# A change to a kernel

A Trainium2 kernel in raw Bass. Each change is traced through the code before it is run; then its result is given, and at the end why.

## The inputs

From the reference program:

~~~python
kernel_name = 'mk_dlrm_tower_d1_rec_r8_fc60b7'
~~~

The reference program's inputs, by name, type and shape:

~~~text
dense_ctx: float32 [512, 16]
ids: int32 [512, 39]
tbl_0: float32 [1250, 16]
tbl_1: float32 [1000, 16]
tbl_2: float32 [1250, 16]
tbl_3: float32 [125000, 16]
tbl_4: float32 [1250, 16]
tbl_5: float32 [1000, 16]
tbl_6: float32 [12500, 16]
tbl_7: float32 [1000, 16]
tbl_8: float32 [12500, 16]
tbl_9: float32 [1000, 16]
tbl_10: float32 [1250, 16]
tbl_11: float32 [1250, 16]
tbl_12: float32 [1000, 16]
tbl_13: float32 [1000, 16]
tbl_14: float32 [125000, 16]
tbl_15: float32 [1250, 16]
tbl_16: float32 [1250, 16]
tbl_17: float32 [1000, 16]
tbl_18: float32 [1250, 16]
tbl_19: float32 [1250, 16]
tbl_20: float32 [1000, 16]
tbl_21: float32 [1250, 16]
tbl_22: float32 [12500, 16]
tbl_23: float32 [125000, 16]
tbl_24: float32 [125000, 16]
tbl_25: float32 [1250, 16]
tbl_26: float32 [1000, 16]
tbl_27: float32 [1000, 16]
tbl_28: float32 [125000, 16]
tbl_29: float32 [125000, 16]
tbl_30: float32 [1000, 16]
tbl_31: float32 [12500, 16]
tbl_32: float32 [125000, 16]
tbl_33: float32 [12500, 16]
tbl_34: float32 [1250, 16]
tbl_35: float32 [1000, 16]
tbl_36: float32 [12500, 16]
tbl_37: float32 [125000, 16]
tbl_38: float32 [12500, 16]
W_top1: float32 [272, 512]
b_top1: float32 [512]
W_top2: float32 [512, 256]
b_top2: float32 [256]
W_top3: float32 [256, 1]
L0_rec_W0: float32 [1521, 128]
L0_rec_W1: float32 [2496, 128]
L0_rec_W2: float32 [2496, 128]
L0_rec_b0: float32 [128]
L0_rec_b1: float32 [128]
L0_rec_b2: float32 [128]
~~~

## The kernel

This version passes the check below.

~~~python
from contextlib import ExitStack
from itertools import cycle
import concourse.bass as bass
import concourse.mybir as mybir
F32 = mybir.dt.float32
F32R = mybir.dt.float32r
I32 = mybir.dt.int32
ALU = mybir.AluOpType
ACT = mybir.ActivationFunctionType
AX_X = mybir.AxisListType.X
P = 128
F = 39
D = 16
B = 512
CB = 32
CN = CB * D
CHUNKS = B // CB
PAIRS = CHUNKS // 2
HALF = 64
L = 128
OFFS = 20
J0 = 3
R0 = J0 * F
T0 = -(-OFFS // J0)
R0_LAST = (OFFS - J0 * (T0 - 1)) * F
T1 = -(-F // 2)
G = 4
H = 2
NG1 = -(-T1 // G)
K0 = -(-T0 // H)
XROWS = 59
NG = 10
GF = P // CB
DOUBLE = 2
C_RING = 4
HL_RING = 2
BY_POOL = 1
TOP = 512
TOP2 = 256
DENSE = 16
def build(nc, table, ids, bases, w0a, w0b, w1s, w1f, w2s, w2f, biases, denseT, wt1, bt1, wt2, bt2, wt3, out):
    ctx = ExitStack()
    with ctx:
        def sb(name, shape, dt=F32):
            return ctx.enter_context(nc.sbuf_tensor(name, shape, dt))
        def bank(name):
            return ctx.enter_context(nc.psum_tensor(name, [P, CN], F32))
        def sem(name):
            return ctx.enter_context(nc.semaphore(name))
        xT = [nc.dram_tensor(f"xT{q}", [XROWS, CN], F32, kind="Internal") for q in range(2)]
        ids_sb = sb("ids_sb", [P, CHUNKS * NG], I32)
        bases_sb = sb("bases_sb", [P, NG], I32)
        rows_sb = sb("rows_sb", [P, 2, NG], I32)
        emb = sb("emb", [P, 2, NG, D])
        xa = sb("xa", [R0, CN])
        xb = sb("xb", [R0, T0, CN])
        xrep = sb("xrep", [P, NG1 + DOUBLE, G, CN])
        zf = sb("zf", [P, C_RING, H, CN])
        hl = sb("hl", [P, HL_RING, 2, H, CN], F32R)
        z0 = sb("z0", [R0, 2, H, CN])
        hl0 = sb("hl0", [R0, K0, 2, H, CN], F32R)
        zb = sb("zb", [P, H, CN])
        hlb = sb("hlb", [P, 2, H, CN], F32R)
        w0_sb = sb("w0_sb", [R0, 2, T0, L], F32R)
        w1_sb = sb("w1_sb", [P, 2, NG1, H, L], F32R)
        w2_sb = sb("w2_sb", [P, 2, NG1, H, L], F32R)
        w1f_sb = sb("w1f_sb", [P, NG1, H, L])
        w2f_sb = sb("w2f_sb", [P, NG1, H, L])
        bias_sb = sb("bias_sb", [P, 3])
        direct01 = sb("direct01", [P, 2, CN])
        direct2 = sb("direct2", [P, CN])
        sums01 = sb("sums01", [P, B])
        sums2 = sb("sums2", [P, B])
        wt3_sb = sb("wt3_sb", [P, TOP2 // P])
        bt1_sb = sb("bt1_sb", [P, TOP // P])
        bt2_sb = sb("bt2_sb", [P, TOP2 // P])
        zf_flat = zf[:].rearrange("p r h n -> p (r h n)")
        NW = NG1 * H * L
        w1_in_sb = zf_flat[:, 0:NW]
        w2_in_sb = zf_flat[:, NW:2 * NW]
        w0f = zf_flat[0:R0, 2 * NW:2 * NW + T0 * L]
        w0_in1 = z0[:, 1].rearrange("p h n -> p (h n)")[:, 0:T0 * L]
        w0f_tiles = w0f.rearrange("p (t l) -> p t l", l=L)
        z_first = [z0[:, 0], z0[:, 1], zb[0:R0], zf[0:R0, 0]]
        xr = [xrep[:, n].rearrange("p g n -> p (g n)") for n in range(DOUBLE)]
        wt1_sb = xr[0][:, 0:2 * TOP].rearrange("p (k m) -> p k m", m=TOP)
        wt2_sb = xr[0][:, 2 * TOP:2 * TOP + TOP // P * TOP2].rearrange("p (k m) -> p k m", m=TOP2)
        wt1d_sb = xr[1][0:DENSE, 0:TOP]
        dense_sb = xr[1][0:DENSE, TOP:TOP + B]
        top1 = zf_flat[:, 0:TOP // P * B].rearrange("p (m b) -> p m b", b=B)
        top2 = zf_flat[:, TOP // P * B:(TOP + TOP2) // P * B].rearrange("p (m b) -> p m b", b=B)
        y_sb = zf_flat[0:1, (TOP + TOP2) // P * B:((TOP + TOP2) // P + 1) * B]
        w_whole = [w0f, w1_in_sb, w2_in_sb]
        w_parts = [[w0_sb[:, s].rearrange("p t l -> p (t l)") for s in range(2)]]
        w_parts += [[w[:, s].rearrange("p g h l -> p (g h l)") for s in range(2)] for w in (w1_sb, w2_sb)]
        acc = [bank("acc0"), bank("acc1")]
        h1 = bank("h1")
        h2 = bank("h2")
        zs = ctx.enter_context(nc.psum_tensor("zs", [P, 2, H, CN], F32))
        ids_in = sem("ids_in")
        small_in = sem("small_in")
        w0_in = sem("w0_in")
        w12_in = sem("w12_in")
        top_in = sem("top_in")
        top_small_in = sem("top_small_in")
        w_step = sem("w_step")
        w_hi = sem("w_hi")
        rows_ready = sem("rows_ready")
        gathers_begun = sem("gathers_begun")
        copies_begun = sem("copies_begun")
        gathered = [sem(f"gathered{q}") for q in range(2)]
        xT_written = [sem(f"xT_written{q}") for q in range(2)]
        x0_loaded = sem("x0_loaded")
        xrep_loaded = [sem(f"xrep_loaded{g}") for g in range(NG1 + DOUBLE)]
        zf_made = sem("zf_made")
        zf_free = sem("zf_free")
        zs_made = sem("zs_made")
        hi_made = sem("hi_made")
        lo_made = sem("lo_made")
        hl_free = sem("hl_free")
        z0_made = sem("z0_made")
        hi0_made = sem("hi0_made")
        lo0_made = sem("lo0_made")
        hl0_free = sem("hl0_free")
        zb_made = sem("zb_made")
        hib_made = sem("hib_made")
        lob_made = sem("lob_made")
        hlb_free = sem("hlb_free")
        h1_ready = sem("h1_ready")
        h2_ready = sem("h2_ready")
        direct01_ready = sem("direct01_ready")
        direct2_ready = sem("direct2_ready")
        sums01_done = sem("sums01_done")
        sums2_done = sem("sums2_done")
        top_done = sem("top_done")
        top_relu = sem("top_relu")
        y_done = sem("y_done")
        y_out = sem("y_out")
        block = ctx.enter_context(nc.Block())
        def group(layer, c, g):
            return c * (2 * NG1) + ((layer - 1) * NG1 + g)
        def split_group(layer, c, g):
            return c * (2 * (NG1 - 1)) + ((layer - 1) * (NG1 - 1) + g - (1 if g > BY_POOL else 0))
        def pool_group(layer, c):
            return c * 2 + (layer - 1)
        def over_pairs(eng, pair):
            pair(0, True, False)
            with eng.Fori(1, PAIRS - 1) as i:
                pair(i, False, False)
            pair(PAIRS - 1, False, True)
        def known(c, *values):
            return isinstance(c, int) and c in values
        def xrep_slot(q, g):
            return q * DOUBLE + g if g < DOUBLE else g + DOUBLE
        def tiles0(k):
            return min(H, T0 - H * k)
        def product0(eng, k, dst):
            n = tiles0(k)
            eng.tensor_tensor(dst[:, 0:n, :], xb[:, H * k:H * k + n, :],
                              xa[:].unsqueeze(1).to_broadcast([R0, n, CN]), ALU.mult).then_inc(z0_made, 1)
        def rest0(eng, c, k):
            n = tiles0(k)
            eng.wait_ge(hi0_made, (c - 1) * K0 + (k + 1))
            eng.tensor_tensor(hl0[:, k, 1, 0:n, :], z0[:, k % 2, 0:n, :], hl0[:, k, 0, 0:n, :].bitcast(F32),
                              ALU.subtract).then_inc(lo0_made, 1)
        @block.sync
        def _(sp):
            sp.dma_start(ids_sb[:], ids).then_inc(ids_in, 16)
            sp.dma_start(bases_sb[:], bases).then_inc(ids_in, 16)
            sp.dma_start(bias_sb[:], biases).then_inc(small_in, 16)
            sp.dma_start(w0f, w0a.rearrange("p t l -> p (t l)")).then_inc(w0_in, 16)
            sp.dma_start(w0_in1, w0b.rearrange("p t l -> p (t l)")).then_inc(w0_in, 16)
            sp.dma_start(w1_in_sb, w1s).then_inc(w12_in, 16)
            sp.dma_start(w2_in_sb, w2s).then_inc(w12_in, 16)
            sp.dma_start(w1f_sb[:].rearrange("p g h l -> p (g h l)"), w1f).then_inc(w12_in, 16)
            sp.dma_start(w2f_sb[:].rearrange("p g h l -> p (g h l)"), w2f).then_inc(w12_in, 16)
            sp.dma_start(wt3_sb[:], wt3).then_inc(top_small_in, 16)
            sp.dma_start(bt1_sb[:], bt1).then_inc(top_small_in, 16)
            sp.dma_start(bt2_sb[:], bt2).then_inc(top_small_in, 16)
            def transpose_x(i, q):
                sp.wait_ge(gathered[q], (i + 1) * (NG * 16))
                sp.sem_inc(copies_begun, 1)
                if not known(i, 0):
                    sp.wait_ge(x0_loaded, (i * 2 + q - 1) * (2 * J0 * 16))
                    sp.sem_inc(copies_begun, 1)
                    for g in range(NG1):
                        sp.wait_ge(xrep_loaded[xrep_slot(q, g)], (i if g < DOUBLE else i * 2 + q - 1) * 32)
                        sp.sem_inc(copies_begun, 1)
                for row0, n0, n1, parts in ((0, 0, NG - 1, P), (0, NG - 1, NG, (F - GF * (NG - 1)) * CB),
                                            (F, 0, (XROWS - F) // GF, P)):
                    dst = bass.AP(tensor=xT[q], offset=(row0 + GF * n0) * CN,
                                  ap=[[D, parts], [GF * CN, n1 - n0], [1, D]])
                    sp.dma_start(dst, emb[0:parts, q, n0:n1, :]).then_inc(xT_written[q], 16)
                sp.wait_ge(xT_written[q], (i + 1) * (3 * 16))
                sp.sem_inc(copies_begun, 1)
            def load_x0(i, q):
                c = i * 2 + q
                if not known(c, 0):
                    sp.wait_ge(z0_made, c * K0)
                for j in range(J0):
                    rows = slice(j * F, (j + 1) * F)
                    sp.dma_start(xa[rows, :], xT[q].ap()[0:F, :]).then_inc(x0_loaded, 16)
                    window = bass.AP(tensor=xT[q], offset=j * CN, ap=[[CN, F], [J0 * CN, T0], [1, CN]])
                    sp.dma_start(xb[rows, :, :], window).then_inc(x0_loaded, 16)
            def load_xrep(i, q, groups):
                c = i * 2 + q
                for g in groups:
                    back = 2 if g < DOUBLE else 1
                    if not (isinstance(c, int) and c < back):
                        if g == BY_POOL:
                            sp.wait_ge(zb_made, pool_group(2, c - back) + 1)
                        else:
                            sp.wait_ge(zs_made, split_group(2, c - back, g) + 1)
                    for a in range(2):
                        src = bass.AP(tensor=xT[q], offset=(2 * G * g + a) * CN,
                                      ap=[[0, HALF], [2 * CN, G], [1, CN]])
                        slot = xrep_slot(q, g)
                        sp.dma_start(xrep[a * HALF:(a + 1) * HALF, slot, :, :], src).then_inc(xrep_loaded[slot], 16)
            early, late = range(DOUBLE), range(DOUBLE, NG1)
            transpose_x(0, 0)
            load_x0(0, 0)
            load_xrep(0, 0, range(0, 2))
            transpose_x(0, 1)
            load_xrep(0, 0, range(2, 3))
            load_x0(0, 1)
            load_xrep(0, 0, range(3, NG1))
            def pair(i, first, last):
                for q in range(2):
                    if last and q == 1:
                        break
                    i1, q1 = (i, 1) if q == 0 else (i + 1, 0)
                    load_xrep(i1, q1, early)
                    if not last:
                        transpose_x(i + 1, q)
                        load_x0(i + 1, q)
                    load_xrep(i1, q1, late)
            over_pairs(sp, pair)
            sp.wait_ge(zb_made, pool_group(2, CHUNKS - 2) + 1)
            sp.wait_ge(zs_made, split_group(2, CHUNKS - 2, 0) + 1)
            sp.dma_start(dense_sb, denseT).then_inc(top_in, 16)
            sp.dma_start(wt1_sb[0:HALF, 0, :], wt1[HALF:P, :]).then_inc(top_in, 16)
            sp.dma_start(wt1_sb[HALF:P, 0, :], wt1[0:HALF, :]).then_inc(top_in, 16)
            sp.dma_start(wt1_sb[:, 1, :], wt1[P:2 * P, :]).then_inc(top_in, 16)
            sp.dma_start(wt1d_sb, wt1[2 * P:, :]).then_inc(top_in, 16)
            sp.dma_start(wt2_sb, wt2.rearrange("(k p) n -> p k n", p=P)).then_inc(top_in, 16)
            sp.wait_ge(y_done, 1)
            sp.dma_start(out.rearrange("b o -> o b"), y_sb).then_inc(y_out, 16)
            sp.wait_ge(y_out, 16)
        @block.gpsimd
        def _(pool):
            def begin_gather(i, q):
                if not known(i, 0):
                    pool.wait_ge(xT_written[q], i * (3 * 16))
                pool.tensor_tensor(rows_sb[:, q, :], ids_sb[:, bass.ds((i * 2 + q) * NG, NG)],
                                   bases_sb[:], ALU.add).then_inc(rows_ready, 1)
                pool.wait_ge(rows_ready, i * 2 + (q + 1))
                pool.sem_inc(gathers_begun, 1)
            def gather(q, gathers):
                for g in gathers:
                    n = min(P, (F - GF * g) * CB)
                    pool.indirect_dma_start(
                        out=emb[0:n, q, g, :], out_offset=None, in_=table,
                        in_offset=bass.IndirectOffsetOnAxis(ap=rows_sb[0:n, q, g:g + 1], axis=0),
                    ).then_inc(gathered[q], 16)
            def product(c, k):
                if k == 0:
                    pool.wait_ge(x0_loaded, (c + 1) * (2 * J0 * 16))
                if not (known(c, 1) and k < 2):
                    pool.wait_ge(lo0_made, (c - 1) * K0 + (k - 1))
                product0(pool, k, z0[:, k % 2])
            def rest_b(layer, c):
                pool.wait_ge(hib_made, pool_group(layer, c) + 1)
                pool.tensor_tensor(hlb[:, 1], zb[:], hlb[:, 0].bitcast(F32), ALU.subtract).then_inc(lob_made, 1)
            pool.wait_ge(ids_in, 32)
            for c in range(3):
                begin_gather(c // 2, c % 2)
                gather(c % 2, range(NG))
            pool.wait_ge(hl0_free, K0)
            def pair(i, first, last):
                for q in range(2):
                    c = i * 2 + q
                    more0 = not (last and q == 1)
                    start = first and q == 0
                    gathers = not known(c, *range(CHUNKS - 3, CHUNKS))
                    if start:
                        product(1, 0)
                        product(1, 1)
                        rest_b(1, 0)
                        rest0(pool, 1, 0)
                        product(1, 2)
                    if more0:
                        rest0(pool, c + 1, 1)
                        product(c + 1, 3)
                    if gathers:
                        begin_gather(i + 1 + q, 1 - q)
                    if more0:
                        rest0(pool, c + 1, 2)
                    if gathers:
                        gather(1 - q, range(0, 1))
                    if not start:
                        rest_b(1, c)
                    if gathers:
                        gather(1 - q, range(1, 2))
                    if more0:
                        rest0(pool, c + 1, 3)
                    if gathers:
                        gather(1 - q, range(2, 6))
                    if not last:
                        product(c + 2, 0)
                    if gathers:
                        gather(1 - q, range(6, NG))
                    rest_b(2, c)
                    if not last:
                        product(c + 2, 1)
                        rest0(pool, c + 2, 0)
                        product(c + 2, 2)
            pair(0, True, False)
            with pool.Fori(1, PAIRS - 2) as i:
                pair(i, False, False)
            pair(PAIRS - 2, False, False)
            pair(PAIRS - 1, False, True)
        @block.vector
        def _(dve):
            h_of = {1: h1, 2: h2}
            def products(dst, layer, c, q, g, half, made):
                in0 = xrep[:, xrep_slot(q, g), half * H:(half + 1) * H, :]
                dve.tensor_tensor(dst, in0, h_of[layer][:].unsqueeze(1).to_broadcast([P, H, CN]),
                                  ALU.mult).then_inc(made, 1)
            def group_products(layer, c, q, g):
                dve.wait_ge(zf_free, group(layer, c, g) + 1)
                products(zf[:, next(zf_slots)], layer, c, q, g, 1, zf_made)
                if g == BY_POOL:
                    if not (known(c, 0) and layer == 1):
                        dve.wait_ge(lob_made, pool_group(layer, c))
                    products(zb[:], layer, c, q, g, 0, zb_made)
                    return
                at = split_group(layer, c, g)
                if not (isinstance(at, int) and at < 2):
                    dve.wait_ge(lo_made, at - 1)
                products(zs[:, made[0] % 2], layer, c, q, g, 0, zs_made)
                made[0] += 1
            def group_rest(layer, c, g, back):
                n = made[0] - 1 - back
                dve.wait_ge(hi_made, split_group(layer, c, g) + 1)
                dve.tensor_tensor(hl[:, n % HL_RING, 1], zs[:, n % 2], hl[:, n % HL_RING, 0].bitcast(F32),
                                  ALU.subtract).then_inc(lo_made, 1)
            def stage(layer, c, q, loaded=None):
                waiting = None
                for g in range(NG1):
                    if loaded is not None:
                        dve.wait_ge(*loaded(g))
                    group_products(layer, c, q, g)
                    if waiting is not None:
                        group_rest(layer, c, waiting, 0 if g == BY_POOL else 1)
                        waiting = None
                    if g != BY_POOL:
                        waiting = g
                group_rest(layer, c, waiting, 0)
            def sum_over_d(sums, direct, c, done):
                dve.tensor_reduce(sums[:, bass.ds(c * CB, CB)],
                                  direct.rearrange("p (b d) -> p b d", d=D), AX_X,
                                  ALU.add).then_inc(done, 1)
            def layer2_sums(c):
                dve.wait_ge(direct2_ready, c + 1)
                sum_over_d(sums2, direct2[:], c, sums2_done)
            def layer01_sums(c, q):
                dve.wait_ge(direct01_ready, (c + 1) * 2)
                sum_over_d(sums01, direct01[:, q], c, sums01_done)
            dve.wait_ge(w0_in, 32)
            dve.tensor_tensor(w0f, w0f, w0_in1, ALU.add).then_inc(w_step, 1)
            dve.wait_ge(w_hi, 3)
            for w, src in zip(w_parts, w_whole):
                dve.tensor_tensor(w[1], src, w[0].bitcast(F32), ALU.subtract).then_inc(w_step, 1)
            dve.wait_ge(x0_loaded, 2 * J0 * 16)
            dve.wait_ge(w_step, 4)
            for k in range(K0):
                product0(dve, k, z_first[k])
            zf_slots = cycle(range(C_RING))
            made = [0]
            def pair(i, first, last):
                for q in range(2):
                    c = i * 2 + q
                    dve.wait_ge(h1_ready, (c + 1) * 2)
                    stage(1, c, q, lambda g: (xrep_loaded[xrep_slot(q, g)],
                                              (i + 1 if g < DOUBLE else c + 1) * 32))
                    if not (first and q == 0):
                        layer2_sums(c - 1)
                        layer01_sums(c - 1, 1 - q)
                    dve.wait_ge(h2_ready, (c + 1) * 2)
                    stage(2, c, q)
            over_pairs(dve, pair)
            layer01_sums(CHUNKS - 1, 1)
            layer2_sums(CHUNKS - 1)
        @block.tensor
        def _(pe):
            pe.sem_inc(zf_free, C_RING)
            pe.sem_inc(hl_free, HL_RING)
            banks = cycle(acc)
            zf_slots = cycle(range(C_RING))
            used = [0]
            def first_layer0():
                bank = next(banks)
                for k in range(K0):
                    pe.wait_ge(z0_made, k + 1)
                    for u in range(tiles0(k)):
                        t = H * k + u
                        rows = R0_LAST if t == T0 - 1 else R0
                        mm = pe.matmul(bank[:], w0f_tiles[0:rows, t, :], z_first[k][0:rows, u, :],
                                       start=(t == 0), stop=(t == T0 - 1))
                    mm.then_inc(hl0_free, 1)
            def layer0(c, bank_read):
                bank = next(banks)
                pe.wait_ge(*bank_read)
                for k in range(K0):
                    n = tiles0(k)
                    pe.wait_ge(hi0_made, (c - 1) * K0 + (k + 1))
                    for part_w, part_z in ((1, 0), (0, 0), (0, 1)):
                        if part_z:
                            pe.wait_ge(lo0_made, (c - 1) * K0 + (k + 1))
                        for u in range(n):
                            t = H * k + u
                            rows = R0_LAST if t == T0 - 1 else R0
                            mm = pe.matmul(bank[:], w0_sb[0:rows, part_w, t, :], hl0[0:rows, k, part_z, u, :],
                                           start=(t == 0 and part_w == 1),
                                           stop=(t == T0 - 1 and part_z == 1))
                    mm.then_inc(hl0_free, 1)
            def layer12(layer, c, bank_read):
                w, wf = ((w1_sb, w1f_sb), (w2_sb, w2f_sb))[layer - 1]
                bank = next(banks)
                pe.wait_ge(*bank_read)
                def split_pass(g, parts, part_w, part_z, stop=False):
                    for u in range(H):
                        mm = pe.matmul(bank[:], w[:, part_w, g, u, :], parts[:, part_z, u, :],
                                       start=False, stop=(stop and u == H - 1))
                    return mm
                def rest_pass(g, back, stop=False):
                    pe.wait_ge(lo_made, split_group(layer, c, g) + 1)
                    split_pass(g, hl[:, (used[0] - 1 - back) % HL_RING], 0, 1, stop).then_inc(hl_free, 1)
                waiting = None
                for g in range(NG1):
                    if g == NG1 - 1:
                        pe.wait_ge(lob_made, pool_group(layer, c) + 1)
                        split_pass(BY_POOL, hlb, 1, 0)
                        split_pass(BY_POOL, hlb, 0, 0)
                        split_pass(BY_POOL, hlb, 0, 1).then_inc(hlb_free, 1)
                    pe.wait_ge(zf_made, group(layer, c, g) + 1)
                    slot = next(zf_slots)
                    for u in range(H):
                        rows = HALF if g == NG1 - 1 and u == H - 1 else P
                        mm = pe.matmul(bank[:], wf[0:rows, g, u, :], zf[0:rows, slot, u, :],
                                       start=(g == 0 and u == 0), stop=False)
                    mm.then_inc(zf_free, 1)
                    if g != BY_POOL:
                        pe.wait_ge(hi_made, split_group(layer, c, g) + 1)
                        parts = hl[:, used[0] % HL_RING]
                        used[0] += 1
                        split_pass(g, parts, 1, 0)
                        split_pass(g, parts, 0, 0)
                    if waiting is not None:
                        rest_pass(waiting, 0 if g == BY_POOL else 1)
                        waiting = None
                    if g != BY_POOL:
                        waiting = g
                rest_pass(waiting, 0, stop=True)
            pe.wait_ge(w_step, 4)
            first_layer0()
            def pair(i, first, last):
                for q in range(2):
                    c = i * 2 + q
                    end = last and q == 1
                    layer12(1, c, (w12_in, 64) if first and q == 0 else (direct01_ready, c * 2 + 1))
                    if not end:
                        layer0(c + 1, (direct01_ready, 1) if first and q == 0 else (direct2_ready, c))
                    layer12(2, c, (direct2_ready, c) if end else (direct01_ready, c * 2 + 2))
            over_pairs(pe, pair)
            pe.wait_ge(top_small_in, 3 * 16)
            pe.wait_ge(top_in, 6 * 16)
            pe.wait_ge(sums01_done, CHUNKS)
            pe.wait_ge(sums2_done, CHUNKS)
            for m in range(TOP // P):
                cols = slice(m * P, (m + 1) * P)
                pe.matmul(zs[:, m // 2, m % 2, :], wt1_sb[:, 0, cols], sums01[:], start=True, stop=False)
                pe.matmul(zs[:, m // 2, m % 2, :], wt1_sb[:, 1, cols], sums2[:], start=False, stop=False)
                pe.matmul(zs[:, m // 2, m % 2, :], wt1d_sb[:, cols], dense_sb, start=False,
                          stop=True).then_inc(top_done, 1)
            pe.wait_ge(direct2_ready, CHUNKS)
            for k in range(TOP // P):
                pe.wait_ge(top_relu, k + 1)
                for m in range(TOP2 // P):
                    mm = pe.matmul(acc[m][:], wt2_sb[:, k, m * P:(m + 1) * P], top1[:, k, :],
                                   start=(k == 0), stop=(k == TOP // P - 1))
                    if k == TOP // P - 1:
                        mm.then_inc(top_done, 1)
            for k in range(TOP2 // P):
                pe.wait_ge(top_relu, TOP // P + k + 1)
                mm = pe.matmul(zs[0:1, 0, 0, :], wt3_sb[:, k:k + 1], top2[:, k, :],
                               start=(k == 0), stop=(k == TOP2 // P - 1))
            mm.then_inc(top_done, 1)
        @block.scalar
        def _(act):
            lo, hi = slice(0, HALF), slice(HALF, P)
            banks = cycle(acc)
            made = [0]
            def relu(dst, src, rows, layer):
                return act.activation(dst, src, ACT.Relu, bias=bias_sb[rows, layer:layer + 1])
            def split0(c, k):
                n = tiles0(k)
                act.wait_ge(hl0_free, (c - 1) * K0 + (k + 1))
                act.wait_ge(z0_made, c * K0 + (k + 1))
                act.copy(hl0[:, k, 0, 0:n, :], z0[:, k % 2, 0:n, :]).then_inc(hi0_made, 1)
            def split12(layer, c, g):
                if g == BY_POOL:
                    if not (known(c, 0) and layer == 1):
                        act.wait_ge(hlb_free, pool_group(layer, c))
                    act.wait_ge(zb_made, pool_group(layer, c) + 1)
                    act.copy(hlb[:, 0], zb[:]).then_inc(hib_made, 1)
                    return
                at = split_group(layer, c, g)
                act.wait_ge(hl_free, at + 1)
                act.wait_ge(zs_made, at + 1)
                act.copy(hl[:, made[0] % HL_RING, 0], zs[:, made[0] % 2]).then_inc(hi_made, 1)
                made[0] += 1
            def layer0(c, q):
                bank = next(banks)
                act.wait_ge(hl0_free, (c + 1) * K0)
                if not known(c, 0):
                    act.wait_ge(zs_made, split_group(1, c - 1, NG1))
                relu(h1[lo, :], bank[lo, :], lo, 0).then_inc(h1_ready, 1)
                relu(h1[hi, :], bank[lo, :], lo, 0).then_inc(h1_ready, 1)
                if not known(c, 0, 1):
                    act.wait_ge(sums01_done, c - 1)
                relu(direct01[hi, q, :], bank[hi, :], hi, 0).then_inc(direct01_ready, 1)
            def layer1(c, q):
                bank = next(banks)
                act.wait_ge(hl_free, split_group(1, c, NG1) + HL_RING)
                if not known(c, 0):
                    act.wait_ge(zs_made, split_group(2, c - 1, NG1))
                relu(h2[lo, :], bank[lo, :], lo, 1).then_inc(h2_ready, 1)
                relu(h2[hi, :], bank[lo, :], lo, 1).then_inc(h2_ready, 1)
                relu(direct01[lo, q, :], bank[hi, :], hi, 1).then_inc(direct01_ready, 1)
            def layer2(c, bank):
                act.wait_ge(hl_free, split_group(2, c, NG1) + HL_RING)
                if not known(c, 0):
                    act.wait_ge(sums2_done, c)
                relu(direct2[:], bank[:], slice(0, P), 2).then_inc(direct2_ready, 1)
            act.wait_ge(small_in, 16)
            act.wait_ge(w12_in, 64)
            act.wait_ge(w_step, 1)
            for w, src in zip(w_parts, w_whole):
                act.copy(w[0], src).then_inc(w_hi, 1)
            layer0(0, 0)
            layer2_bank = [None]
            def pair(i, first, last):
                for q in range(2):
                    c = i * 2 + q
                    start = first and q == 0
                    for g in range(NG1):
                        split12(1, c, g)
                        if start and g:
                            split0(1, g - 1)
                        if g in (0, 2) and not start and not (last and q == 1):
                            split0(c + 1, 2 + g // 2)
                        if g == 2 and not start:
                            layer2(c - 1, layer2_bank[0])
                    layer1(c, q)
                    for g in range(NG1):
                        split12(2, c, g)
                        if g == 2 and not (last and q == 1):
                            layer0(c + 1, 1 - q)
                        if g in (2, 4) and not last:
                            split0(c + 2, g // 2 - 1)
                    layer2_bank[0] = next(banks)
            over_pairs(act, pair)
            layer2(CHUNKS - 1, layer2_bank[0])
            act.wait_ge(top_small_in, 3 * 16)
            for m in range(TOP // P):
                act.wait_ge(top_done, m + 1)
                act.activation(top1[:, m, :], zs[:, m // 2, m % 2, :], ACT.Relu,
                               bias=bt1_sb[:, m:m + 1]).then_inc(top_relu, 1)
            for m in range(TOP2 // P):
                act.wait_ge(top_done, TOP // P + m + 1)
                act.activation(top2[:, m, :], acc[m][:], ACT.Relu,
                               bias=bt2_sb[:, m:m + 1]).then_inc(top_relu, 1)
            act.wait_ge(top_done, TOP // P + TOP2 // P + 1)
            act.copy(y_sb, zs[0:1, 0, 0, :]).then_inc(y_done, 1)
def kernel(**inputs):
    import numpy as np
    import concourse.bacc as bacc
    from concourse.bass_utils import run_bass_kernel_spmd
    a = {n: np.asarray(v) for n, v in inputs.items()}
    tables = [a[f"tbl_{f}"] for f in range(F)]
    first_row = np.cumsum([0] + [t.shape[0] for t in tables[:-1]])
    ids = np.zeros((B, NG * GF), np.int32)
    ids[:, :F] = a["ids"]
    ids = ids.reshape(CHUNKS, CB, NG, GF).transpose(3, 1, 0, 2).reshape(P, CHUNKS * NG)
    bases = np.zeros(NG * GF, np.int32)
    bases[:F] = first_row
    bases = np.repeat(bases.reshape(NG, GF).T, CB, axis=0)
    w0 = a["L0_rec_W0"].reshape(F, F, L)
    w0a = np.zeros((J0, F, T0, L), w0.dtype)
    w0b = np.zeros((J0, F, T0, L), w0.dtype)
    f = np.arange(F)
    for k in range(OFFS):
        t, j = divmod(k, J0)
        w0a[j, :, t] = w0[f, (f + k) % F]
        if k:
            w0b[j, :, t] = w0[(f + k) % F, f]
    w12 = []
    for name in ("L0_rec_W1", "L0_rec_W2"):
        w = np.zeros((NG1 * G * P, L), a[name].dtype)
        w[:F * HALF] = a[name]
        w = w.reshape(NG1, 2, H, P, L).transpose(1, 3, 0, 2, 4).reshape(2, P, NG1 * H * L)
        w12.append((w[0], w[1]))
    arrays = {
        "table": np.concatenate(tables, axis=0),
        "ids": ids,
        "bases": bases,
        "w0a": w0a.reshape(R0, T0, L),
        "w0b": w0b.reshape(R0, T0, L),
        "w1s": w12[0][0],
        "w1f": w12[0][1],
        "w2s": w12[1][0],
        "w2f": w12[1][1],
        "biases": np.stack([a["L0_rec_b0"], a["L0_rec_b1"], a["L0_rec_b2"]], axis=1),
        "denseT": a["dense_ctx"].T,
        "wt1": a["W_top1"],
        "bt1": a["b_top1"].reshape(TOP // P, P).T,
        "wt2": a["W_top2"],
        "bt2": a["b_top2"].reshape(TOP2 // P, P).T,
        "wt3": a["W_top3"].reshape(TOP2 // P, P).T,
    }
    arrays = {n: np.ascontiguousarray(v) for n, v in arrays.items()}
    nc = bacc.Bacc("TRN2", target_bir_lowering=False, num_devices=1)
    args = {n: nc.dram_tensor(n, v.shape, mybir.dt.from_np(v.dtype), kind="ExternalInput").ap()
            for n, v in arrays.items()}
    y = nc.dram_tensor("y", (B, 1), F32, kind="ExternalOutput").ap()
    build(nc, out=y, **args)
    r = run_bass_kernel_spmd(nc, [arrays], core_ids=[0])
    return r.results[0]["y"]
~~~

## The check

Each version is built for the chip and then run in the instruction-level simulator with its race detector on. The run must end, and the outputs must be finite and agree with the reference within bounds. A version can fail by a data race, a semaphore race, a deadlock, NaN or inf, wrong values, a read of memory that it has not written, or a refusal by the build. The simulator fills memory that was never written with NaN and refuses most reads of bytes that still belong to an earlier tile. The race detector takes semaphore waits and drains, with what follows from them, as order. Queue order serves between TensorE's matmuls and transposes, except in the row-tile case below; on another engine it does not order a compute instruction's write after an earlier compute instruction's read, whatever the distance. It also counts as data races, when nothing orders them, two engines on one PSUM bank and 32-partition quadrant, reads included; two matmuls from different row tiles of one tiling mode into one bank and quadrant; and two Pool instructions in which different Q7 cores both read or both write the same 16 partitions, the cores being counted from each operand's start partition. A wait on an engine's compute instruction covers its earlier compute instructions. Most reads of SBUF or PSUM bytes last written under another tensor's name are refused, padding included.

## Change 1, to the kernel above

~~~diff
--- before.py
+++ after.py
@@ -34,7 +34,9 @@
 DOUBLE = 2
 C_RING = 4
 HL_RING = 2
-BY_POOL = 1
+BY_POOL = {1: (1,), 2: (1, 3)}
+POOLS = sum(len(g) for g in BY_POOL.values())
+SPLITS = 2 * NG1 - POOLS
 TOP = 512
 TOP2 = 256
 DENSE = 16
@@ -118,6 +120,7 @@
         hi_made = sem("hi_made")
         lo_made = sem("lo_made")
         hl_free = sem("hl_free")
+        z00_made = sem("z00_made")
         z0_made = sem("z0_made")
         hi0_made = sem("hi0_made")
         lo0_made = sem("lo0_made")
@@ -139,10 +142,12 @@
         block = ctx.enter_context(nc.Block())
         def group(layer, c, g):
             return c * (2 * NG1) + ((layer - 1) * NG1 + g)
+        def pools_before(layer, g):
+            return (len(BY_POOL[1]) if layer == 2 else 0) + sum(1 for b in BY_POOL[layer] if b < g)
         def split_group(layer, c, g):
-            return c * (2 * (NG1 - 1)) + ((layer - 1) * (NG1 - 1) + g - (1 if g > BY_POOL else 0))
-        def pool_group(layer, c):
-            return c * 2 + (layer - 1)
+            return c * SPLITS + ((layer - 1) * NG1 + g - pools_before(layer, g))
+        def pool_group(layer, c, g):
+            return c * POOLS + pools_before(layer, g)
         def over_pairs(eng, pair):
             pair(0, True, False)
             with eng.Fori(1, PAIRS - 1) as i:
@@ -156,8 +161,9 @@
             return min(H, T0 - H * k)
         def product0(eng, k, dst):
             n = tiles0(k)
+            made = z0_made if k else z00_made
             eng.tensor_tensor(dst[:, 0:n, :], xb[:, H * k:H * k + n, :],
-                              xa[:].unsqueeze(1).to_broadcast([R0, n, CN]), ALU.mult).then_inc(z0_made, 1)
+                              xa[:].unsqueeze(1).to_broadcast([R0, n, CN]), ALU.mult).then_inc(made, 1)
         def rest0(eng, c, k):
             n = tiles0(k)
             eng.wait_ge(hi0_made, (c - 1) * K0 + (k + 1))
@@ -196,7 +202,9 @@
             def load_x0(i, q):
                 c = i * 2 + q
                 if not known(c, 0):
-                    sp.wait_ge(z0_made, c * K0)
+                    sp.wait_ge(z00_made, c)
+                    sp.sem_inc(copies_begun, 1)
+                    sp.wait_ge(z0_made, c * (K0 - 1))
                 for j in range(J0):
                     rows = slice(j * F, (j + 1) * F)
                     sp.dma_start(xa[rows, :], xT[q].ap()[0:F, :]).then_inc(x0_loaded, 16)
@@ -207,8 +215,10 @@
                 for g in groups:
                     back = 2 if g < DOUBLE else 1
                     if not (isinstance(c, int) and c < back):
-                        if g == BY_POOL:
-                            sp.wait_ge(zb_made, pool_group(2, c - back) + 1)
+                        if g in BY_POOL[2]:
+                            sp.wait_ge(zb_made, pool_group(2, c - back, g) + 1)
+                        elif g == NG1 - 1:
+                            sp.wait_ge(zf_made, group(2, c - back, g) + 1)
                         else:
                             sp.wait_ge(zs_made, split_group(2, c - back, g) + 1)
                     for a in range(2):
@@ -235,7 +245,7 @@
                         load_x0(i + 1, q)
                     load_xrep(i1, q1, late)
             over_pairs(sp, pair)
-            sp.wait_ge(zb_made, pool_group(2, CHUNKS - 2) + 1)
+            sp.wait_ge(zb_made, pool_group(2, CHUNKS - 2, 1) + 1)
             sp.wait_ge(zs_made, split_group(2, CHUNKS - 2, 0) + 1)
             sp.dma_start(dense_sb, denseT).then_inc(top_in, 16)
             sp.dma_start(wt1_sb[0:HALF, 0, :], wt1[HALF:P, :]).then_inc(top_in, 16)
@@ -263,13 +273,13 @@
                         in_offset=bass.IndirectOffsetOnAxis(ap=rows_sb[0:n, q, g:g + 1], axis=0),
                     ).then_inc(gathered[q], 16)
             def product(c, k):
-                if k == 0:
+                if k < 2:
                     pool.wait_ge(x0_loaded, (c + 1) * (2 * J0 * 16))
                 if not (known(c, 1) and k < 2):
                     pool.wait_ge(lo0_made, (c - 1) * K0 + (k - 1))
                 product0(pool, k, z0[:, k % 2])
-            def rest_b(layer, c):
-                pool.wait_ge(hib_made, pool_group(layer, c) + 1)
+            def rest_b(layer, c, g):
+                pool.wait_ge(hib_made, pool_group(layer, c, g) + 1)
                 pool.tensor_tensor(hlb[:, 1], zb[:], hlb[:, 0].bitcast(F32), ALU.subtract).then_inc(lob_made, 1)
             pool.wait_ge(ids_in, 32)
             for c in range(3):
@@ -279,41 +289,38 @@
             def pair(i, first, last):
                 for q in range(2):
                     c = i * 2 + q
-                    more0 = not (last and q == 1)
                     start = first and q == 0
                     gathers = not known(c, *range(CHUNKS - 3, CHUNKS))
                     if start:
                         product(1, 0)
                         product(1, 1)
-                        rest_b(1, 0)
+                        rest_b(1, 0, 1)
                         rest0(pool, 1, 0)
                         product(1, 2)
-                    if more0:
-                        rest0(pool, c + 1, 1)
-                        product(c + 1, 3)
+                        rest0(pool, 1, 1)
+                        product(1, 3)
+                        rest0(pool, 1, 2)
+                        rest0(pool, 1, 3)
+                        product(2, 0)
                     if gathers:
                         begin_gather(i + 1 + q, 1 - q)
-                    if more0:
-                        rest0(pool, c + 1, 2)
+                        gather(1 - q, range(0, 3))
+                    if not start:
+                        rest_b(1, c, 1)
                     if gathers:
-                        gather(1 - q, range(0, 1))
-                    if not start:
-                        rest_b(1, c)
-                    if gathers:
-                        gather(1 - q, range(1, 2))
-                    if more0:
-                        rest0(pool, c + 1, 3)
-                    if gathers:
-                        gather(1 - q, range(2, 6))
-                    if not last:
-                        product(c + 2, 0)
-                    if gathers:
-                        gather(1 - q, range(6, NG))
-                    rest_b(2, c)
+                        gather(1 - q, range(3, NG))
                     if not last:
                         product(c + 2, 1)
                         rest0(pool, c + 2, 0)
+                    rest_b(2, c, 1)
+                    if not last:
                         product(c + 2, 2)
+                        rest0(pool, c + 2, 1)
+                    rest_b(2, c, 3)
+                    if not last:
+                        product(c + 2, 3)
+                        rest0(pool, c + 2, 2)
+                        rest0(pool, c + 2, 3)
             pair(0, True, False)
             with pool.Fori(1, PAIRS - 2) as i:
                 pair(i, False, False)
@@ -326,16 +333,18 @@
                 in0 = xrep[:, xrep_slot(q, g), half * H:(half + 1) * H, :]
                 dve.tensor_tensor(dst, in0, h_of[layer][:].unsqueeze(1).to_broadcast([P, H, CN]),
                                   ALU.mult).then_inc(made, 1)
-            def group_products(layer, c, q, g):
+            def float_products(layer, c, q, g):
                 dve.wait_ge(zf_free, group(layer, c, g) + 1)
                 products(zf[:, next(zf_slots)], layer, c, q, g, 1, zf_made)
-                if g == BY_POOL:
-                    if not (known(c, 0) and layer == 1):
-                        dve.wait_ge(lob_made, pool_group(layer, c))
+            def split_products(layer, c, q, g):
+                if g in BY_POOL[layer]:
+                    at = pool_group(layer, c, g)
+                    if not known(at, 0):
+                        dve.wait_ge(lob_made, at)
                     products(zb[:], layer, c, q, g, 0, zb_made)
                     return
                 at = split_group(layer, c, g)
-                if not (isinstance(at, int) and at < 2):
+                if not known(at, 0, 1):
                     dve.wait_ge(lo_made, at - 1)
                 products(zs[:, made[0] % 2], layer, c, q, g, 0, zs_made)
                 made[0] += 1
@@ -349,11 +358,16 @@
                 for g in range(NG1):
                     if loaded is not None:
                         dve.wait_ge(*loaded(g))
-                    group_products(layer, c, q, g)
+                    if layer == 2 and g == NG1 - 1:
+                        split_products(layer, c, q, g)
+                        float_products(layer, c, q, g)
+                    else:
+                        float_products(layer, c, q, g)
+                        split_products(layer, c, q, g)
                     if waiting is not None:
-                        group_rest(layer, c, waiting, 0 if g == BY_POOL else 1)
+                        group_rest(layer, c, waiting, 0 if g in BY_POOL[layer] else 1)
                         waiting = None
-                    if g != BY_POOL:
+                    if g not in BY_POOL[layer]:
                         waiting = g
                 group_rest(layer, c, waiting, 0)
             def sum_over_d(sums, direct, c, done):
@@ -386,6 +400,10 @@
                     if not (first and q == 0):
                         layer2_sums(c - 1)
                         layer01_sums(c - 1, 1 - q)
+                        if not last:
+                            dve.wait_ge(lo0_made, c * K0 + 3)
+                            dve.wait_ge(x0_loaded, (c + 3) * (2 * J0 * 16))
+                            product0(dve, 0, z0[:, 0])
                     dve.wait_ge(h2_ready, (c + 1) * 2)
                     stage(2, c, q)
             over_pairs(dve, pair)
@@ -401,7 +419,7 @@
             def first_layer0():
                 bank = next(banks)
                 for k in range(K0):
-                    pe.wait_ge(z0_made, k + 1)
+                    pe.wait_ge(*((z0_made, k) if k else (z00_made, 1)))
                     for u in range(tiles0(k)):
                         t = H * k + u
                         rows = R0_LAST if t == T0 - 1 else R0
@@ -436,13 +454,15 @@
                 def rest_pass(g, back, stop=False):
                     pe.wait_ge(lo_made, split_group(layer, c, g) + 1)
                     split_pass(g, hl[:, (used[0] - 1 - back) % HL_RING], 0, 1, stop).then_inc(hl_free, 1)
+                def pool_passes(g, stop=False):
+                    pe.wait_ge(lob_made, pool_group(layer, c, g) + 1)
+                    split_pass(g, hlb, 1, 0)
+                    split_pass(g, hlb, 0, 0)
+                    split_pass(g, hlb, 0, 1, stop).then_inc(hlb_free, 1)
                 waiting = None
                 for g in range(NG1):
-                    if g == NG1 - 1:
-                        pe.wait_ge(lob_made, pool_group(layer, c) + 1)
-                        split_pass(BY_POOL, hlb, 1, 0)
-                        split_pass(BY_POOL, hlb, 0, 0)
-                        split_pass(BY_POOL, hlb, 0, 1).then_inc(hlb_free, 1)
+                    if g == (NG1 - 1 if layer == 1 else 3):
+                        pool_passes(1)
                     pe.wait_ge(zf_made, group(layer, c, g) + 1)
                     slot = next(zf_slots)
                     for u in range(H):
@@ -450,18 +470,20 @@
                         mm = pe.matmul(bank[:], wf[0:rows, g, u, :], zf[0:rows, slot, u, :],
                                        start=(g == 0 and u == 0), stop=False)
                     mm.then_inc(zf_free, 1)
-                    if g != BY_POOL:
+                    if g not in BY_POOL[layer]:
                         pe.wait_ge(hi_made, split_group(layer, c, g) + 1)
                         parts = hl[:, used[0] % HL_RING]
                         used[0] += 1
                         split_pass(g, parts, 1, 0)
                         split_pass(g, parts, 0, 0)
                     if waiting is not None:
-                        rest_pass(waiting, 0 if g == BY_POOL else 1)
+                        rest_pass(waiting, 0 if g in BY_POOL[layer] else 1)
                         waiting = None
-                    if g != BY_POOL:
+                    if g not in BY_POOL[layer]:
                         waiting = g
-                rest_pass(waiting, 0, stop=True)
+                rest_pass(waiting, 0, stop=(layer == 1))
+                if layer == 2:
+                    pool_passes(3, stop=True)
             pe.wait_ge(w_step, 4)
             first_layer0()
             def pair(i, first, last):
@@ -506,13 +528,17 @@
             def split0(c, k):
                 n = tiles0(k)
                 act.wait_ge(hl0_free, (c - 1) * K0 + (k + 1))
-                act.wait_ge(z0_made, c * K0 + (k + 1))
+                if k == 0:
+                    act.wait_ge(z00_made, c + 1)
+                else:
+                    act.wait_ge(z0_made, c * (K0 - 1) + k)
                 act.copy(hl0[:, k, 0, 0:n, :], z0[:, k % 2, 0:n, :]).then_inc(hi0_made, 1)
             def split12(layer, c, g):
-                if g == BY_POOL:
-                    if not (known(c, 0) and layer == 1):
-                        act.wait_ge(hlb_free, pool_group(layer, c))
-                    act.wait_ge(zb_made, pool_group(layer, c) + 1)
+                if g in BY_POOL[layer]:
+                    at = pool_group(layer, c, g)
+                    if not known(at, 0):
+                        act.wait_ge(hlb_free, at)
+                    act.wait_ge(zb_made, at + 1)
                     act.copy(hlb[:, 0], zb[:]).then_inc(hib_made, 1)
                     return
                 at = split_group(layer, c, g)
@@ -534,12 +560,12 @@
                 bank = next(banks)
                 act.wait_ge(hl_free, split_group(1, c, NG1) + HL_RING)
                 if not known(c, 0):
-                    act.wait_ge(zs_made, split_group(2, c - 1, NG1))
+                    act.wait_ge(zf_made, group(2, c - 1, NG1))
                 relu(h2[lo, :], bank[lo, :], lo, 1).then_inc(h2_ready, 1)
                 relu(h2[hi, :], bank[lo, :], lo, 1).then_inc(h2_ready, 1)
                 relu(direct01[lo, q, :], bank[hi, :], hi, 1).then_inc(direct01_ready, 1)
             def layer2(c, bank):
-                act.wait_ge(hl_free, split_group(2, c, NG1) + HL_RING)
+                act.wait_ge(hlb_free, pool_group(2, c, NG1))
                 if not known(c, 0):
                     act.wait_ge(sums2_done, c)
                 relu(direct2[:], bank[:], slice(0, P), 2).then_inc(direct2_ready, 1)
@@ -558,17 +584,19 @@
                         split12(1, c, g)
                         if start and g:
                             split0(1, g - 1)
-                        if g in (0, 2) and not start and not (last and q == 1):
-                            split0(c + 1, 2 + g // 2)
+                        if g == 0 and not start and not (last and q == 1):
+                            split0(c + 1, 3)
                         if g == 2 and not start:
                             layer2(c - 1, layer2_bank[0])
                     layer1(c, q)
+                    if not last:
+                        split0(c + 2, 0)
                     for g in range(NG1):
                         split12(2, c, g)
                         if g == 2 and not (last and q == 1):
                             layer0(c + 1, 1 - q)
-                        if g in (2, 4) and not last:
-                            split0(c + 2, g // 2 - 1)
+                        if g in (1, 3) and not last:
+                            split0(c + 2, 1 + g // 2)
                     layer2_bank[0] = next(banks)
             over_pairs(act, pair)
             layer2(CHUNKS - 1, layer2_bank[0])
~~~

### Trace

1. The diff, hunk by hunk.
- Constants: `BY_POOL` becomes a dict, with POOLS = 3 and SPLITS = 7. New semaphore `z00_made`.
- `split_group`, `pool_group` and `pools_before` are renumbered. `product0` increments `z00_made` for k=0.
- SP: `load_x0` waits on two counts. `load_xrep` waits on `zb_made` for g=1,3 and `zf_made` for g=4. The tail wait is renumbered.
- Pool: `product` waits on x0 for k<2, `rest_b` takes g, the pair body is reordered, and products k=0 go only to chunks 1 and 2.
- DVE: products are split in two functions, the order is swapped for layer 2 g=4, and a k=0 product of chunk c+2 into `z0[:, 0]` is added.
- PE: `pool_passes`, with layer 2 ending on group 3 in `hlb`.
- ACT: `split0`, `split12`, the waits of `layer1` and `layer2`, and the placement of `split0`.

2. Numbering. K0=4, NG1=5, CHUNKS=16. Layer 1 splits g=0,2,3,4 give 7c..7c+3. Layer 2 splits g=0,2,4 give 7c+4, 7c+5, 7c+6. `split_group(1,c,5)` = 7c+4 and `split_group(2,c,5)` = 7c+7. Pool groups are 3c, 3c+1, 3c+2, and `pool_group(2,c,5)` = 3c+3. All are dense.

3. Does the odd 7 break the slots inside `Fori`? The body is a pair: 14 splits, even for `zs` and `hl` (2 slots), on DVE, ACT and PE alike. `zf` takes 20 per pair over 4 slots, and the acc banks 6 over 2. The parities repeat.

4. Reuse of `zs`. DVE waits `lo_made >= at-1`. Layer 1 g=3: at=7c+2 needs 7c+1, and rest(0) gave it. g=4 needs 7c+2, and rest(2) gave it. Layer 2 g=4: at=7c+6 needs 7c+5, while rest(2) at g=3 has made 7c+6. No DVE self-deadlock. The wait also covers DVE's own read of the slot, and ACT's through `hi_made`.

5. `hlb` and `zb`, now used three times a chunk. ACT at layer 2 g=3 waits `hlb_free >= 3c+2`, which PE's `pool_passes(1)` at g==3 supplies before any wait on group 3. That pass needs `lob_made >= 3c+2` from `rest_b(2,c,1)`. DVE writes `zb` for g=3 only at `lob_made >= 3c+2`, after ACT and Pool have read it. Next chunk's `zb` needs 3c+3, from `rest_b(2,c,3)`. These close.

6. `z0[:, 0]` is now written by DVE for chunk c+2, c=1..13, so chunks 3..15. Chunk 0 is DVE's, 1 and 2 Pool's: every chunk once. The old content is (c+1, k=2), read by ACT's `split0` and Pool's `rest0`. DVE waits `lo0_made >= 4c+3`, which is exactly `rest0(c+1,2)`, and that waited for `hi0_made`. Pool's `product(c+2,2)` overwrites at `lo0_made >= 4(c+1)+1`, after `rest0(c+2,0)`. Slot 1: `product(c+2,1)` waits 4(c+1), covering `rest0(c+1,3)`, also against Pool's own read.

7. Who reads `xa` and `xb`? DVE and Pool both wait (c+3)*96 for chunk c+2. `load_x0` for chunk n waits `z00_made >= n` and `z0_made >= 3n`, so both engines' reads have ended.

8. Can `z00_made` be met by the wrong increment? Increment 2 (Pool) follows `x0_loaded` 192, which SP issues after seeing 1. Increment 3 (Pool) follows lo0 >= 3. Increment 4 (DVE, c=1) waits lo0 >= 7, after `rest0(2,2)`, itself after Pool's `product(2,0)`. Increment c+3 needs x0 of chunk c+2, loaded after SP's wait for c+2. ACT's wait for chunk n precedes lo0 of (n,2). The order is total. `z0_made`: three from DVE, then Pool, whose first follows `hl0_free` 4, so PE's waits 1..3 are past.

9. Deadlock at the start. Pool: `product(1,0)`, `product(1,1)`, `rest_b(1,0,1)` (ACT g=1), then rests k=0..3 against ACT `split0(1,g-1)` at g=1..4. `split0(1,2)` needs z0_made 3+2=5, met by `product(1,2)`. `product(2,0)` needs x0 288: SP needs z00>=2, z0>=6, given by `product(1,3)`, and gathers of chunk 2 issued before the loop. ACT `split0(2,0)` needs z00>=3 and `hl0_free` 5, from PE `layer0(1)` k=0, whose operands are ready. No cycle.

10. A middle chunk c. DVE between stages waits lo0 4c+3 and x0 of c+2. lo0 comes from Pool in chunk c-1, fed by ACT `split0(c+1,2)` at layer 2 g=3. x0 of c+2 needs `product(c+1,3)`, gathers of c+2 made in Pool's chunk c-1, and xrep waits on chunk c-1's layer 2. Nothing there needs DVE's stage 2 of c. ACT order: layer1(c), split0(c+2,0), g=1, split0(c+2,1), g=2, layer0(c+1), g=3, split0(c+2,2). Pool order: product 1, rest 0, rest_b 1, product 2, rest 1, rest_b 3, product 3, rest 2, rest 3. Each `rest0` and `rest_b` wait of Pool meets an ACT item in the same order. `rest0(c+2,3)` is served by ACT at g=0 of chunk c+1, which needs DVE's first split. That split needs h1, not Pool's later items.

11. PE in that chunk: `layer0(c+1)` precedes layer 2, so `hl0_free` for `split0(c+2,k)` arrives without layer 2. `layer0` needs `lo0_made` of (c+1,3), given at Pool's end of chunk c-1, and `direct2_ready >= c`, given at ACT g=2. Closed.

12. The last chunks. c=13 makes chunk 15 k=0 (DVE) and 1..3 (Pool). ACT does `split0(15,3)` at c=14 g=0; c=14 and 15 ask for no more. Gathers stop at c=12 with chunk 15. Pool's pair 6 runs with integer c, so the guard works.

13. Moved reader waits. h2 is rewritten at `zf_made >= 10c`; the last layer 2 read is the g=4 float product, now issued last, so its completion covers the split one. h1 waits `zs_made` 7(c-1)+4, still the last of layer 1. SP's reload of group 4 waits `zf_made` 10c, group 3 `zb_made` 3c: each the last DVE reader. These also keep ACT and DVE off one PSUM bank, which the Trainium skill's PSUM page names as a collision.

14. Acc bank. Layer 2's last matmul is in `pool_passes(3)`, and ACT's `layer2` waits `hlb_free >= 3c+3`, its increment. `start` stays on the first float matmul, alone, as the same page asks of a group's first matmul. Layer 1 still ends in `rest_pass`, which `hl_free` covers. In sum each of layer 2's groups 1 and 3 gets its three passes with its own w2 columns.

15. Top phase: PE writes `zs` after its waits for `lo_made` of the last split. `dense_sb` lies in slot 1, last read by chunk 14 g=1 before `zb_made` 3*14+2. Operands are the same kinds as before, with no new space.

16. Forecast: no fault found. The riskiest new access is DVE's write of `z0[:, 0]`, closed by `dve.wait_ge(lo0_made, c * K0 + 3)`. What remains is the chance of a missed order among five engines.

Verdict before the run: it passes the check (chance of passing: 87 in 100).

### Result

The version passed the check.

## Why change 1 passed

A near version failed with a data race:

~~~text
RaceCondition: Single-core race (core 0)
WRITE(xa) without proper synchronization with prior op READ(xa) which is Pool instruction #81, but this WRITE is only synchronized with Pool instructions through #66. The current op is SDMA packets on HWDGE queue of SP (qSPDynamicHW) engines 0,1,2,3,4,5,6,7,8,9,10,11,12 (#66 on engine 0).
Prior Instruction I-593 :  PL TensorTensor wait:S[lo0_made]>=8 out=[dt.float32@z0_set+1024:[[2048, 117], [1, 1024]]] in=[dt.float32@xb_set+1024:[[3584, 117], [1, 1024]], dt.float32@xa_set:[[512, 117], [0, 2], [1, 512]]] op=AluOpType.mult  update:S[z0_made]++1
[cut]
~~~

From that version to this one:

~~~diff
--- before.py
+++ after.py
@@ -274,5 +274,5 @@
                     ).then_inc(gathered[q], 16)
             def product(c, k):
-                if k == 0:
+                if k < 2:
                     pool.wait_ge(x0_loaded, (c + 1) * (2 * J0 * 16))
                 if not (known(c, 1) and k < 2):
~~~

The easiest place to break was `xa` and `xb`, because the change splits their readers. From chunk 3 on, DVE makes product k=0 and waits for the load itself, so Pool no longer reaches that wait through `product(c, 0)`. Pool's next read is k=1. The line that keeps it right is `if k < 2:` over `pool.wait_ge(x0_loaded, (c + 1) * (2 * J0 * 16))`.

The near version had `if k == 0:`. Its message fits: `lo0_made>=8` with output `z0_set+1024` and input `xb_set+1024` is `product(3, 1)`, since (3-1)*4+0 = 8 and H*1*512 = 1024. The value 8 comes from Pool's own `rest0` of chunk 2, k=3, and says nothing of the load. The write is likely the chunk 3 `load_x0`. It waits only for `z00_made` 3 and `z0_made` 9, both reached before `product(3, 1)`. The chunk 4 load waits for `z0_made` 12, which covers that product.

In the passing version product k=1 waits for `x0_loaded` 384 after the chunk 3 load, and k=2 and k=3 follow through `lo0_made`. In the kernel before the change Pool made k=0 under that wait, which protected k=1 behind it. The rule, that a compute engine's read and a DMA's write of the same bytes need a wait or an explicit drain, or what follows from them, between them, comes from the check and the message. On a chip Pool could multiply the previous chunk's rows (not run).

The trace in hindsight. The forecast was right. Step 7 decided it: both engines wait `(c+3)*96` for chunk c+2, and the next load waits for `z00_made` n and `z0_made` 3n. That gives 384 for chunk 3, the wait the near version lacked at k=1. It did not single out the k=1 condition, and step 16 ranked `z0[:, 0]` as riskier, while the near version shows a fault at `xa`. The pass settles, for the checker only, step 16's remaining doubt about a missed order among the five engines. No step rested on left-out lines.

To carry over. When one of several products that read a reloaded buffer moves to another engine, check that the first read left on the old engine has its own wait for the load, and that the reload waits for the readers on both engines.
